# A change to a kernel

A Trainium2 kernel in raw Bass. Each change is traced through the code before it is run; then its result is given, and at the end why.

## The inputs

From the reference program:

~~~python
kernel_name = 'mk_decoder_preln_d1_seqx_r8_1fa57f'
~~~

The reference program's inputs, by name, type and shape:

~~~text
x: float32 [8, 128, 512]
ctx_4096: float32 [8, 128, 512]
mask_BxSxS2_bk0: bool [8, 128, 128]
L0_attn_freqs_cos: float32 [1, 64]
L0_attn_freqs_sin: float32 [1, 64]
L0_attn_wq: float32 [4096, 512]
L0_attn_wk: float32 [1024, 512]
L0_attn_wv: float32 [1024, 512]
L0_attn_wo: float32 [512, 4096]
L0_attn_k_cache: float32 [128, 32, 8, 128]
L0_attn_v_cache: float32 [128, 32, 8, 128]
L0_attn_block_idx: int32 [16]
L0_xattn_position_bias: float32 [32, 128, 128]
L0_xattn_ln_weight: float32 [512]
L0_xattn_w_q: float32 [4096, 512]
L0_xattn_w_k: float32 [4096, 512]
L0_xattn_w_v: float32 [4096, 512]
L0_xattn_w_out: float32 [512, 4096]
L0_ffn_W1: float32 [512, 2048]
L0_ffn_b1: float32 [2048]
L0_ffn_W2: float32 [2048, 512]
L0_ffn_b2: float32 [512]
~~~

## The kernel

This version passes the check below. Parts that the changes do not touch are left out, as marked.

~~~python
from contextlib import ExitStack
import concourse.bass as bass
from concourse import mybir
F32 = mybir.dt.float32
F32R = mybir.dt.float32r
U8 = mybir.dt.uint8
I32 = mybir.dt.int32
ALU = mybir.AluOpType
ACT = mybir.ActivationFunctionType
AX_X = mybir.AxisListType.X
P = 128
B, D = 8, 512
C = D // P
TOK = B * P
HALF = TOK // 2
NH, NKV = 32, 8
REP = NH // NKV
TOPK, BLOCK, NBLK = 16, 32, 128
T = TOPK * BLOCK + P
KT = T // P
KB = T // BLOCK
# ... lines 22 to 24 left out
UNITS = 2 * NH
# ... lines 26 to 29 left out
def decoder_layer(nc, x, ctxT, mask, fcos, fsin, wq, wk, wv, wo, kc, vc, bidx,
                  xbias, lnw, xwq, xwk, xwv, xwo, w1, b1, w2, b2, out):
    with ExitStack() as ctx:
        def sb(stack, name, shape, dt=F32):
            return stack.enter_context(nc.sbuf_tensor(name, shape, dt))
        def pair(stack, name, shape):
            return sb(stack, name + "_hi", shape, F32R), sb(stack, name + "_lo", shape, F32R)
        def sem(name):
# ... lines 38 to 81 stand in the diff
            xwk_raw = sb(ph, "xwk_raw", [P, 2, C, P])
            xwk_hi, xwk_lo = pair(ph, "xwk", [P, 2, C, P])
            xwq_raw = sb(ph, "xwq_raw", [P, 2, C, P])
# ... lines 85 to 91 stand in the diff
            anykey = sb(ph, "anykey", [P, B])
            sb(ph, "shift3", [P, 8])
# ... lines 94 to 100 stand in the diff
                xprob = sb(lo_, "xprob", [P, 2, 4, P])
                xscore = sb(lo_, "xscore", [P, 2, 4, P])
# ... lines 103 to 108 stand in the diff
            w1_hi, w1_lo = pair(ph, "w1", [P, 2, C, P])
            w2_raw = sb(ph, "w2_raw", [P, 2, D])
            w2_hi, w2_lo = pair(ph, "w2", [P, 2, D])
# ... lines 112 to 122 left out
        bank = ctx.enter_context(nc.psum_tensor("bank", [P, 8, 512], F32))
# ... lines 124 to 129 left out
        L = {}
# ... lines 131 to 133 left out
        s_rope = sem("rope_made")
        s_x0T, s_kvmm, s_knew, s_ktr, s_kvev = (sem(n) for n in (
            "x0_transposed", "kv_product", "knew_roped", "knew_transposed", "kv_evacuated"))
        s_wqraw = [sem(f"wqraw_in{i}") for i in range(2)]
        s_woraw = [sem(f"woraw_in{i}") for i in range(2)]
        s_factor, s_xnv = sem("factors_made"), sem("scaled_by_vector")
# ... lines 140 to 147 stand in the diff
        s_xraw = {n: [sem(f"x{n}raw_in{i}") for i in range(2)] for n in ("q", "k", "o", "bias")}
        s_xvraw = sem("xvraw_in")
        c = {n: sem("c_" + n) for n in (
            "qwhi", "qwlo", "kwhi", "kwlo", "vwhi", "vwlo", "owhi", "owlo", "comb", "S", "score", "max", "exp",
            "tr", "pThi", "pTlo", "pv", "ohi", "osum", "oThi", "oTlo", "q", "qhi", "qlo", "k", "khi", "klo", "v", "vhi", "vlo",
            "rinv", "wo", "y", "res")}
        s_w1raw = [sem(f"w1raw_in{i}") for i in range(2)]
        s_w2raw = [sem(f"w2raw_in{i}") for i in range(2)]
        s_b = sem("b2_in")
        s_b1 = sem("b1_in")
        f = {n: sem("f_" + n) for n in (
# ... lines 159 to 165 stand in the diff
        XT_bank, XQ_bank, XK_bank, XV_bank = (bank[:, i, :] for i in (2, 4, 5, 6))
        XO_last = bank[:, 3, :]
        XW_last = [bank[:, i, :] for i in (7, 5, 6, 4)]
        XW_bank = [bank[:, i, :] for i in (7, 7, 7, 4)]
        H_bank = [bank[:, 4 + i, :] for i in range(2)]
        Y_bank = [[bank[:, i, :] for i in banks] for banks in ((6, 7, 0, 1), (2, 3, 6, 7))]
        LN3_bank = (4, 5, 6, 7, 2, 3, 2, 3)
        def unit_of(n):
# ... lines 174 to 184 stand in the diff
            sp.dma_start(rope[:, 0, 0:64], fcos.partition_broadcast(P)).then_inc(s_rope_in, 16)
            sp.dma_start(rope[:, 1, 0:64], fsin.partition_broadcast(P)).then_inc(s_rope_in, 16)
            sp.dma_start(idx_sb[:, :], bidx).then_inc(s_idx_in, 16)
            for b in range(4):
                sp.dma_start(xacc[:, b, :], x[b]).then_inc(s_x[b], 16)
            sp.dma_start(wq_raw[:, 0], wq[0]).then_inc(s_wqraw[0], 16)
# ... lines 191 to 197 left out
            for t in range(TOPK):
# ... lines 199 to 204 left out
                if t == 3:
                    sp.dma_start(wq_raw[:, 1], wq[1]).then_inc(s_wqraw[1], 16)
# ... lines 207 to 209 left out
                             vc[bass.ds(blk, 1)].rearrange("a t n -> (a t) n")).then_inc(s_vcache, 16)
            for h in range(2):
# ... lines 212 to 217 stand in the diff
                h, hp = it * 4 + u // 2, (u // 2) % 2
                if not isinstance(h, int) or h + 3 < NH:
                    sp.wait_ge(a["rot"], h + 2)
                    sp.dma_start(wq_raw[:, (hp + 1) % 2],
                                 wq[bass.ds(h + 3, 1)].rearrange("a p c n -> (a p) c n"))\
                      .then_inc(s_wqraw[(hp + 1) % 2], 16)
                if not isinstance(h, int) or h + 2 < NH:
                    sp.wait_ge(a["wohi"], h + 1)
# ... lines 226 to 247 stand in the diff
            for h in range(2):
                sp.dma_start(bias_sb[:, h], xbias[h]).then_inc(s_xraw["bias"][h], 16)
            sp.dma_start(xwk_raw[:, 1], xwk[1]).then_inc(s_xraw["k"][1], 16)
            sp.dma_start(xwq_raw[:, 1], xwq[1]).then_inc(s_xraw["q"][1], 16)
            sp.wait_ge(a["wo"], LAST1)
# ... lines 253 to 308 left out
        def _(pool):
# ... lines 310 to 318 left out
            def rotate(h, hp, loads):
                pool.wait_ge(s_wqraw[hp], loads)
                if h is not None:
                    pool.wait_ge(a["wqhi"], h)
                    pool.wait_ge(a["wqlo"], h)
# ... lines 324 to 339 stand in the diff
            def split_lo(dst, raw, hi, hi_sem, h, lo_sem):
                pool.wait_ge(hi_sem, h + 1)
# ... lines 342 to 365 stand in the diff
            pool.wait_ge(s_mask, 16)
            g.tensor_scalar(negmask[:, :, :], mask_sb[:, :, :], -NEG, NEG, ALU.mult, ALU.add).then_inc(s_neg, 1)
            def bias_mask(n, slot, half, hp, loads):
                pool.wait_ge(s_xraw["bias"][hp], loads)
                g.tensor_tensor(comb[:, slot], bias_sb[:, hp].unsqueeze(1).to_broadcast([P, 4, P]),
# ... lines 371 to 376 stand in the diff
            def c_step(it, u):
                n = it * 4 + u
                h, hp = it * 2 + u // 2, (u // 2) % 2
                static = isinstance(h, int)
                if not static or n + 2 < UNITS:
                    pool.wait_ge(c["score"], n + 1)
                    h2, half2 = unit_of(n + 2) if static else (h + 1, u % 2)
                    loads = (h2 // 2 + 1 if static else it + (u // 2 + 1) // 2 + 1) * 16
# ... lines 385 to 417 left out
        def _(act):
            s = nc.scalar
            def copy(dst, src):
                return s.activation(dst, src, ACT.Copy)
# ... lines 422 to 430 left out
            def ln_scale(half, tiles):
                act.wait_ge(s_factor, half + 1)
                for b in tiles:
                    s.activation(xn2[:, b, :], xacc[:, b, :], ACT.Identity, bias=nrm[:, 4, b:b + 1],
                                 scale=nrm[:, 6, b:b + 1]).then_inc(L[2, "xn"], 1)
            def second_hi(half, chunks):
                for ch in chunks:
                    act.wait_ge(L[2, "tr"], 4 * half + ch + 1)
                    s.activation(xT_hi[:, ch, half * HALF:(half + 1) * HALF], LN2_bank[half][ch], ACT.Copy,
                                 scale=lnw_sb[:, ch:ch + 1]).then_inc(L[2, "hi"], 1)
# ... lines 441 to 453 left out
            def wq_split(h, hp):
                act.wait_ge(a["rot"], h + 1)
                copy(wq_hi[:, hp], wq_rot[:, :, :]).then_inc(a["wqhi"], 1)
            def raw_split(hi, raw, in_sem, loads, out_sem):
                act.wait_ge(in_sem, loads)
                copy(hi, raw).then_inc(out_sem, 1)
            def k_group(grp, slot):
                copy(K_hi[:, slot].rearrange("p (b t) -> p b t", t=BLOCK), K_all[:, :, grp, :]).then_inc(a["Khi"], 1)
# ... lines 462 to 472 stand in the diff
            first_sqrt(1, slice(0, 1))
            first_sqrt(2, slice(1, 4))
            act.wait_ge(L[1, "tr"], 1)
            copy(x0T[:, :, :], bank[:, ln_bank(1, 0), :].rearrange("p (c n) -> p c n", c=C)).then_inc(s_x0T, 1)
# ... lines 477 to 492 left out
            for i in range(2, 4):
                exps(0, 0, i)
            kv_evac(1)
            act.wait_ge(s_kvev, 4)
# ... lines 497 to 546 stand in the diff
            def xq_evac(n, k, cnt):
                act.wait_ge(c["q"], cnt)
                copy(xq_hi[:, k], XQ_bank).then_inc(c["qhi"], 1)
            def c_exps(n, slot):
                for i in range(4):
                    act.wait_ge(c["max"], n + 1)
                    s.activation(xprob[:, slot, i, :], xscore[:, slot, i, :], ACT.Exp,
                                 bias=negmax[:, slot, i:i + 1], scale=1.0,
                                 accum_out=rowsum[:, slot, i:i + 1]).then_inc(c["exp"], 1)
            def residual(tiles):
                for b in tiles:
                    act.wait_ge(L[2, "xn"], b + 1)
                    s.activation(xacc[:, b, :], xacc[:, b, :], ACT.Identity, bias=nrm[:, 9, b:b + 1],
                                 scale=nrm[:, 8, b:b + 1]).then_inc(c["res"], 1)
            def v_evac(half, j, cnt, src=XV_bank):
# ... lines 562 to 573 stand in the diff
            ln_sqrt(2, 3)
            v_evac(1, 0, 3, V_first[2])
# ... lines 576 to 586 left out
            def c_step(it, u):
# ... lines 588 to 590 left out
                more1, more2 = (not static or n + 1 < UNITS), (not static or n + 2 < UNITS)
# ... lines 592 to 626 left out
            def prob_hi(n):
                act.wait_ge(c["tr"], n + 1)
                copy(xpT[:, :, 0, :], XT_bank.rearrange("p (t n) -> p t n", t=4)).then_inc(c["pThi"], 1)
            def out_hi(n):
                act.wait_ge(c["pv"], n + 1)
                copy(xoT_hi[:, n % 2], XO_last).then_inc(c["oThi"], 1)
# ... lines 633 to 676 left out
        def _(dve):
# ... lines 678 to 732 left out
            def k_rope(m):
                dve.wait_ge(s_kvmm, m + 1)
                src = bank[:, 4 + m % 2, :].rearrange("p (g e n) -> p g e n", g=4, e=2)
# ... lines 736 to 739 left out
                for e in range(2):
                    cos = rope[:, 0, e * 64:(e + 1) * 64].unsqueeze(1).to_broadcast([P, 4, 64])
# ... lines 742 to 748 left out
                v.tensor_tensor(q_lo[:, k], M_bank, q_hi[:, k], ALU.subtract).then_inc(a["qlo"], 1)
            def k_group(grp, slot, cnt):
                dve.wait_ge(a["Khi"], cnt)
                v.tensor_tensor(K_lo[:, slot].rearrange("p (b t) -> p b t", t=BLOCK), K_all[:, :, grp, :],
                                K_hi[:, slot].rearrange("p (b t) -> p b t", t=BLOCK),
                                ALU.subtract).then_inc(a["Klo"], 1)
            def v_group(grp, slot, cnt):
                dve.wait_ge(a["Vhi"], cnt)
                v.tensor_tensor(V_lo[:, slot], V_all[:, :, bass.ds(grp * P, P)] if not isinstance(grp, int)
                                else V_all[:, :, grp * P:(grp + 1) * P],
                                V_hi[:, slot], ALU.subtract).then_inc(a["Vlo"], 1)
            def maxes(n, slot, i):
# ... lines 761 to 769 stand in the diff
                                       xacc[:, 4 * half + i, :], ALU.mult, ALU.add).then_inc(sems["y"], 1)
# ... lines 771 to 786 left out
            k_group(0, 0, 1)
# ... lines 788 to 832 stand in the diff
            ln_stats(0)
# ... lines 834 to 840 stand in the diff
                                xV_hi[:, half, 2 * j:2 * j + 2, :], ALU.subtract).then_inc(c["vlo"], 1)
            def xq_lo_evac(k, cnt):
                dve.wait_ge(c["qhi"], cnt)
                v.tensor_tensor(xq_lo[:, k], XQ_bank, xq_hi[:, k], ALU.subtract).then_inc(c["qlo"], 1)
# ... lines 845 to 860 left out
            def second_outer(half):
# ... lines 862 to 867 left out
                v.scalar_tensor_tensor(nrm[:, 4, sl], meanvar[:, sl, 0], -1.0, nrm[:, 6, sl],
                                       ALU.mult, ALU.mult).then_inc(s_factor, 1)
            def second_lo(half):
                for ch in range(C):
                    dve.wait_ge(L[2, "hi"], 4 * half + ch + 1)
                    cols = slice(half * HALF, (half + 1) * HALF)
# ... lines 874 to 884 stand in the diff
            xk_lo_evac(0, 1)
# ... lines 886 to 888 left out
            v_evac(1, 0, 3, V_first[2])
# ... lines 890 to 944 left out
                    v.tensor_tensor(xq_lo[:, k], XQ_bank, xq_hi[:, k], ALU.subtract).then_inc(c["qlo"], 1)
# ... lines 946 to 980 left out
                v.tensor_tensor(xoT_lo[:, n % 2], XO_last, xoT_hi[:, n % 2], ALU.subtract).then_inc(c["oTlo"], 1)
# ... lines 982 to 1059 left out
        def _(pe):
            t = nc.tensor
            def mm3(dst, w, m, start, stop):
                t.matmul(dst, w[0], m[0], start=start, stop=False)
                t.matmul(dst, w[0], m[1], start=False, stop=False)
                return t.matmul(dst, w[1], m[0], start=False, stop=stop)
# ... lines 1066 to 1098 left out
            def k_transpose(m):
                pe.wait_ge(s_knew, m + 1)
                if m:
                    pe.wait_ge(s_kvev, 3)
# ... lines 1103 to 1117 stand in the diff
                if m == 3:
                    pe.wait_ge(s_kvev, 1)
                pe.wait_ge(s_kvraw[m], 16)
                for ch in range(C):
                    last = t.matmul(bank[:, KV_BANK[m], :], x0T[:, ch, :], kv_raw[:, m, ch, :],
# ... lines 1123 to 1150 left out
            for i in range(2, 4):
                pe.wait_ge(a["exp"], i - 1)
                scores(0, 0, 0, i)
            k_transpose(1)
            def a_out(m, hp, i, M):
# ... lines 1156 to 1225 stand in the diff
                    pe.wait_ge(c["vlo"], cnt)
                for tt in range(2):
                    tok = (4 * half + 2 * j + tt) * P
                    for ch in range(C):
                        last = mm3(dst[:, tt * 2 * P:(tt + 1) * 2 * P], [z[:, ch, tok:tok + P] for z in cT],
                                   [z[:, ch, :] for z in (xwv_hi, xwv_lo)], ch == 0, ch == C - 1)
                last.then_inc(c["v"], 1)
# ... lines 1233 to 1248 left out
            def c_scores(n, k):
                pe.wait_ge(c["qlo"], n + 1)
                pe.wait_ge(c["klo"], n + 1)
                for i in range(4):
                    cols = slice(i * P, (i + 1) * P)
# ... lines 1254 to 1268 stand in the diff
            first_queries(0)
# ... lines 1270 to 1272 left out
            pe.wait_ge(c["vlo"], 3)
# ... lines 1274 to 1467 left out
~~~

## The check

Each version is built for the chip and then run in the instruction-level simulator with its race detector on. The run must end, and the outputs must be finite and agree with the reference within bounds. A version can fail by a data race, a semaphore race, a deadlock, NaN or inf, wrong values, a read of memory that it has not written, or a refusal by the build. The simulator fills memory that was never written with NaN and refuses most reads of bytes that still belong to an earlier tile.

## Change 1, to the kernel above

~~~diff
--- before.py
+++ after.py
@@ -38,44 +38,47 @@
             return ctx.enter_context(nc.semaphore(name))
         xacc = sb(ctx, "xacc", [P, B, D])
         xT_hi, xT_lo = pair(ctx, "xT", [P, C, TOK])
+        WX = 2 * C * P
+        wx_raw = sb(ctx, "wx_raw", [P, WX])
+        wx_hi = sb(ctx, "wx_hi", [P, WX + 128], F32R)
+        wx_lo = sb(ctx, "wx_lo", [P, WX + 128], F32R)
         ident = sb(ctx, "ident", [P, P])
         stats = sb(ctx, "stats", [P, B, 6])
         meanvar = sb(ctx, "meanvar", [P, B, 2])
         nrm = sb(ctx, "nrm", [P, 10, B])
         negmax = sb(ctx, "negmax", [P, 2, 4])
-        rowsum = sb(ctx, "rowsum", [P, 2, 4])
-        rinv = sb(ctx, "rinv", [P, 2, 4])
-        sb(ctx, "shift2", [P, 8])
+        rowsum = sb(ctx, "rowsum", [P, 4, 4])
+        rinv = sb(ctx, "rinv", [P, 4, 4])
+        idx_sb = sb(ctx, "idx_sb", [1, TOPK], I32)
+        sb(ctx, "shift2", [P, 40])
+        wq_raw, wq_hi, wq_lo = (z[:, 0:WX].rearrange("p (a c n) -> p a c n", a=2, c=C)
+                                for z in (wx_raw, wx_hi, wx_lo))
+        xwv_raw = wx_raw[:, :].rearrange("p (c n) -> p c n", c=C)
+        xwv_hi, xwv_lo = (z[:, 64:64 + WX].rearrange("p (c n) -> p c n", c=C) for z in (wx_hi, wx_lo))
         with ExitStack() as ph:
-            sb(ph, "shift1", [P, 80])
+            sb(ph, "shift1", [P, 32])
             K_all = sb(ph, "K_all", [P, KB, NKV, BLOCK])
             V_all = sb(ph, "V_all", [P, KT, NKV * P])
             K_hi, K_lo = pair(ph, "K", [P, 2, T])
             q_hi, q_lo = pair(ph, "q", [P, 2, HALF])
-            wq_raw = sb(ph, "wq_raw", [P, 2, C, P])
-            wq_cos = sb(ph, "wq_cos", [P, C, P])
+            wq_rot = sb(ph, "wq_rot", [P, C, P])
             wq_sin = sb(ph, "wq_sin", [P, C, P])
-            wq_rot = sb(ph, "wq_rot", [P, C, P])
-            wq_hi, wq_lo = pair(ph, "wq", [P, 2, C, P])
-            V_hi, V_lo = pair(ph, "V", [P, 2, KT, P])
             wo_raw = sb(ph, "wo_raw", [P, 2, D])
-            wo_hi, wo_lo = pair(ph, "wo", [P, 2, D])
             rope = sb(ph, "rope", [P, 2, P])
             ropeq = sb(ph, "ropeq", [P, 2, P])
-            idx_sb = sb(ph, "idx_sb", [1, TOPK], I32)
-            sb(ph, "shift5", [P, 112])
+            V_hi, V_lo = pair(ph, "V", [P, 2, KT, P])
+            wo_hi, wo_lo = pair(ph, "wo", [P, 2, D])
             with ExitStack() as pro:
+                knew = sb(pro, "knew", [P, 3, D])
                 kv_raw = sb(pro, "kv_raw", [P, 4, C, D])
-                knew = sb(pro, "knew", [P, 3, D])
                 xn1 = sb(pro, "xn1", [P, B, D])
                 x0T = sb(pro, "x0T", [P, C, P])
             with ExitStack() as lo_:
-                prob = sb(lo_, "prob", [P, 2, 4, T])
-                pT_hi, pT_lo = pair(lo_, "pT", [P, KT, HALF])
+                pT_lo = sb(lo_, "pT_lo", [P, 2, KT, HALF], F32R)
+                pT_hi = sb(lo_, "pT_hi", [P, KT, HALF], F32R)
                 oT_hi, oT_lo = pair(lo_, "oT", [P, HALF])
-                sb(lo_, "ahead3", [P, 64])
-                xwv_raw = sb(lo_, "xwv_raw", [P, C, 2 * P])
-                xwv_hi, xwv_lo = pair(lo_, "xwv", [P, C, 2 * P])
+                probT = sb(lo_, "probT", [P, 2, KB, P])
+                prob = sb(lo_, "prob", [P, 2, T])
         with ExitStack() as ph:
             cT_hi, cT_lo = pair(ph, "cT", [P, C, TOK])
             c_raw = sb(ph, "c_raw", [P, 2, TOK])
@@ -85,7 +88,6 @@
             xwq_hi, xwq_lo = pair(ph, "xwq", [P, 2, C, P])
             bias_sb = sb(ph, "bias_sb", [P, 2, P])
             mask_sb = sb(ph, "mask_sb", [P, B, P], U8)
-            negmask = sb(ph, "negmask", [P, B, P])
             lnw_sb = sb(ph, "lnw_sb", [P, D])
             xwo_raw = sb(ph, "xwo_raw", [P, 2, D])
             xwo_hi, xwo_lo = pair(ph, "xwo", [P, 2, D])
@@ -94,7 +96,6 @@
             comb = sb(ph, "comb", [P, 2, 4, P])
             xq_hi, xq_lo = pair(ph, "xq", [P, 2, HALF])
             xk = sb(ph, "xk", [P, 2, 4, 2, P], F32R)
-            xV_hi, xV_lo = pair(ph, "xV", [P, 2, 4, 2 * P])
             with ExitStack() as pro:
                 xn2 = sb(pro, "xn2", [P, B, D])
             with ExitStack() as lo_:
@@ -103,6 +104,9 @@
                 xpT = sb(lo_, "xpT", [P, 4, 2, P], F32R)
                 xo = sb(lo_, "xo", [P, 2, 4, P])
                 xoT_hi, xoT_lo = pair(lo_, "xoT", [P, 2, HALF])
+                xV_hi, xV_lo = pair(lo_, "xV", [P, 2, 4, 2 * P])
+                sb(lo_, "shift5", [P, 64])
+                negmask = sb(lo_, "negmask", [P, B, P])
         with ExitStack() as ph:
             sb(ph, "shift6", [P, 80])
             w1_raw = sb(ph, "w1_raw", [P, 2, C, P])
@@ -140,8 +144,9 @@
         c_res1 = sem("c_res_half1")
         a_rot1, c_r1, c_s1 = sem("a_rot_products"), sem("c_reciprocal"), sem("c_score_hi")
         a = {n: sem("a_" + n) for n in (
-            "Khi", "Klo", "Vhi", "Vlo", "rot", "wqhi", "wqlo", "wohi", "wolo", "S", "max", "exp", "tr",
+            "Khi", "Klo", "Vhi", "Vlo", "rot", "wqhi", "wqlo", "wohi", "wolo", "S", "max", "exp", "turned",
             "pThi", "pTlo", "pv", "oThi", "oTlo", "q", "qhi", "qlo", "rinv", "wo", "y")}
+        s_pT = [sem(f"pT_in{i}") for i in range(2)]
         s_ctx, s_mask, s_lnw = [sem(f"ctx_in{i}") for i in range(2)], sem("mask_in"), sem("lnw_in")
         s_lasto, s_xb = sem("last_outputs_scaled"), sem("residual_and_bias")
         s_chi, s_clo, s_neg, s_any = sem("ctx_hi_made"), sem("ctx_lo_made"), sem("negmask_made"), sem("anykey_made")
@@ -159,7 +164,8 @@
             "w1hi", "w1lo", "w2hi", "w2lo", "h", "gelu", "hhi", "hlo", "y", "ysum", "sum", "finite", "fin")}
         s_out = sem("out_written")
         S_bank = [bank[:, 2 * i:2 * i + 2, 0:TH] for i in range(2)]
-        T_bank = [bank[:, 4 + i, :] for i in range(2)]
+        W_bank = [bank[:, 4 + i, :] for i in range(2)]
+        W_last = [bank[:, i, :] for i in (0, 1, 2, 4)]
         O_bank, M_bank = bank[:, 6, :], bank[:, 7, :]
         XS_bank = bank[:, 0:2, :].rearrange("p b (t n) -> p (b t) n", t=2)
         XO_bank = bank[:, 2:4, :].rearrange("p b (t n) -> p (b t) n", t=2)
@@ -174,11 +180,16 @@
             last = {UNITS - 4: (NH - 2, 0), UNITS - 3: (NH - 1, 0), UNITS - 2: (NH - 2, 1), UNITS - 1: (NH - 1, 1)}
             return last[n] if n in last else (n // 2, n % 2)
         LN2_bank = [[bank[:, i, :] for i in banks] for banks in ((0, 1, 2, 3), (2, 3, 7, 6))]
-        V_first = [bank[:, i, :] for i in (4, 6, 7, 5)]
+        V_first = [bank[:, i, :] for i in (7, 3, 6, 5)]
         def ln_bank(p, b):
             return LN3_bank[b] if p == 3 else b % 4
         KV_BANK = (4, 5, 4, 6)
         LAST1 = 4 * UNITS
+        TURN = 16 * 16
+        def by_quarter(t):
+            return t.rearrange("p (i t n) -> p i t n", i=4, t=4)
+        def by_token(t):
+            return t.rearrange("p (t i n) -> p i t n", t=4, i=4)
         block = ctx.enter_context(nc.Block())
         @block.sync
         def _(sp):
@@ -212,6 +223,15 @@
                 sp.dma_start(wo_raw[:, h], wo[h]).then_inc(s_woraw[h], 16)
             sp.wait_ge(a["rot"], 1)
             sp.dma_start(wq_raw[:, 0], wq[2]).then_inc(s_wqraw[0], 16)
+            def a_turn(n, it, u):
+                sp.wait_ge(a["turned"], 4 * n + 4)
+                if not isinstance(n, int) or n > 1:
+                    sp.wait_ge(a["pv"], n - 1)
+                for i in range(4):
+                    for j in range(4):
+                        from_ = probT[i * 32:(i + 1) * 32, u % 2].rearrange("p (t j) n -> p t j n", j=4)[:, :, j, :]
+                        sp.dma_start(pT_lo[j * 32:(j + 1) * 32, u % 2, :, i * P:(i + 1) * P].bitcast(F32), from_)\
+                          .then_inc(s_pT[u % 2], 16)
             def a_load(it, u):
                 if u % 2:
                     return
@@ -226,22 +246,35 @@
                     sp.wait_ge(a["wolo"], h + 1)
                     sp.dma_start(wo_raw[:, hp], wo[bass.ds(h + 2, 1)].rearrange("a p n -> (a p) n"))\
                       .then_inc(s_woraw[hp], 16)
+            def c_first(n):
+                if n == UNITS - 6:
+                    sp.wait_ge(a["Vlo"], NH // 2)
+                    for ch in range(2):
+                        sp.dma_start(c_raw[:, ch, :], ctxT[:, ch, :]).then_inc(s_ctx[ch], 16)
+                    sp.wait_ge(a["rot"], NH)
+                    sp.dma_start(xwv_raw[:, :, :], xwv[0]).then_inc(s_xvraw, 16)
+                if UNITS - 4 <= n < UNITS - 2:
+                    ch = n - (UNITS - 6)
+                    sp.wait_ge(s_clo, ch - 1)
+                    sp.dma_start(c_raw[:, ch % 2, :], ctxT[:, ch, :]).then_inc(s_ctx[ch % 2], 16)
+            sp.wait_ge(s_ktr, 2)
+            a_turn(0, 0, 0)
             a_load(0, 0)
-            with sp.Fori(0, 7) as it:
+            for u in range(1, 9):
+                a_turn(u, 0, u)
+                a_load(0, u)
+            with sp.Fori(1, 7) as it:
                 for u in range(1, 9):
+                    a_turn(it * 8 + u, it, u)
                     a_load(it, u)
             for u in range(1, 8):
+                if u == 7:
+                    sp.wait_ge(a["S"], LAST1)
+                    sp.dma_start(xwk_raw[:, 0], xwk[0]).then_inc(s_xraw["k"][0], 16)
+                    sp.dma_start(xwq_raw[:, 0], xwq[0]).then_inc(s_xraw["q"][0], 16)
+                a_turn(56 + u, 7, u)
                 a_load(7, u)
-            for ch in range(C):
-                if ch == 0:
-                    sp.wait_ge(a["Vlo"], NH // 2)
-                    sp.dma_start(xwv_raw[:, :, :], xwv[0]).then_inc(s_xvraw, 16)
-                elif ch >= 2:
-                    sp.wait_ge(s_clo, ch - 1)
-                sp.dma_start(c_raw[:, ch % 2, :], ctxT[:, ch, :]).then_inc(s_ctx[ch % 2], 16)
-            sp.wait_ge(a["S"], LAST1)
-            sp.dma_start(xwk_raw[:, 0], xwk[0]).then_inc(s_xraw["k"][0], 16)
-            sp.dma_start(xwq_raw[:, 0], xwq[0]).then_inc(s_xraw["q"][0], 16)
+                c_first(56 + u)
             sp.dma_start(mask_sb[:, :, :], mask).then_inc(s_mask, 16)
             for ch in range(C):
                 sp.dma_start(lnw_sb[:, ch:ch + 1], lnw[ch * P:(ch + 1) * P].rearrange("(p a) -> p a", a=1)).then_inc(s_lnw, 16)
@@ -324,16 +357,17 @@
                 cos = ropeq[:, 0, :].unsqueeze(1).to_broadcast([P, C, P])
                 src = wq_raw[:, hp]
                 half = P // 2
-                g.tensor_tensor(wq_cos[:, :, :], src, cos, ALU.mult)
+                g.tensor_tensor(wq_rot[:, :, :], src, cos, ALU.mult)
                 for e in range(2):
                     s_ = ropeq[:, 1, e * half:(e + 1) * half].unsqueeze(1).to_broadcast([P, C, half])
                     last = g.tensor_tensor(wq_sin[:, :, e * half:(e + 1) * half],
                                            src[:, :, (1 - e) * half:(2 - e) * half], s_, ALU.mult)
                 return last
-            def split_wq(h, hp, loads, first=False):
+            def rotate_wq(h, hp, loads, first=False):
                 rotate(None if first else h, hp, loads).then_inc(a_rot1, 1)
                 pool.wait_ge(a_rot1, h + 1)
-                g.tensor_tensor(wq_rot[:, :, :], wq_cos[:, :, :], wq_sin[:, :, :], ALU.add).then_inc(a["rot"], 1)
+                g.tensor_tensor(wq_rot[:, :, :], wq_rot[:, :, :], wq_sin[:, :, :], ALU.add).then_inc(a["rot"], 1)
+            def low_wq(h, hp):
                 pool.wait_ge(a["wqhi"], h + 1)
                 pool.wait_ge(a["rot"], h + 1)
                 g.tensor_tensor(wq_lo[:, hp], wq_rot[:, :, :], wq_hi[:, hp], ALU.subtract).then_inc(a["wqlo"], 1)
@@ -342,24 +376,38 @@
                 g.tensor_tensor(dst, raw, hi, ALU.subtract).then_inc(lo_sem, 1)
             pool.wait_ge(s_rope, 1)
             for h in range(2):
-                split_wq(h, h, 16, first=(h == 0))
+                rotate_wq(h, h, 16, first=(h == 0))
+                low_wq(h, h)
             split_lo(wo_lo[:, 0], wo_raw[:, 0], wo_hi[:, 0], a["wohi"], 0, a["wolo"])
+            rotate_wq(2, 0, 32)
             def a_step(it, u):
+                n = it * 8 + u
                 h, hp = it * 4 + u // 2, (u // 2) % 2
-                if u % 2 == 0 and (not isinstance(h, int) or h + 2 < NH):
-                    split_wq(h + 2, hp, (it * 2 + u // 4 + 2) * 16)
-                if u % 2 == 1 and (not isinstance(h, int) or h + 1 < NH):
-                    split_lo(wo_lo[:, 1 - hp], wo_raw[:, 1 - hp], wo_hi[:, 1 - hp], a["wohi"], h + 1, a["wolo"])
-                if isinstance(h, int) and UNITS - 6 <= it * 8 + u < UNITS - 2:
-                    ch = it * 8 + u - (UNITS - 6)
+                static = isinstance(n, int)
+                if not static or n:
+                    for j in range(KT):
+                        pool.wait_ge(a["pThi"], KT * n - KT + j + 1)
+                        g.tensor_tensor(pT_lo[:, (u - 1) % 2, j, :], pT_lo[:, (u - 1) % 2, j, :].bitcast(F32),
+                                        pT_hi[:, j, :], ALU.subtract).then_inc(a["pTlo"], 1)
+                if u % 2 == 0:
+                    if not static or h + 2 < NH:
+                        low_wq(h + 2, hp)
+                    if not static or 0 < h < NH:
+                        split_lo(wo_lo[:, hp], wo_raw[:, hp], wo_hi[:, hp], a["wohi"], h, a["wolo"])
+                elif not static or h + 3 < NH:
+                    rotate_wq(h + 3, 1 - hp, (it * 2 + (u // 2 + 1) // 2 + 2) * 16)
+                if static and UNITS - 5 <= n < UNITS - 1:
+                    ch = n - (UNITS - 5)
                     split_lo(cT_lo[:, ch, :], c_raw[:, ch % 2, :], cT_hi[:, ch, :], s_chi, ch, s_clo)
-            a_step(0, 0)
-            with pool.Fori(0, 7) as it:
+            for u in range(9):
+                a_step(0, u)
+            with pool.Fori(1, 7) as it:
                 for u in range(1, 9):
                     a_step(it, u)
-            for u in range(1, 8):
+            for u in range(1, 9):
                 a_step(7, u)
-            split_lo(xwv_lo[:, :, :], xwv_raw[:, :, :], xwv_hi[:, :, :], c["vwhi"], 0, c["vwlo"])
+                if u == 6:
+                    split_lo(xwv_lo[:, :, :], xwv_raw[:, :, :], xwv_hi[:, :, :], c["vwhi"], 0, c["vwlo"])
             for h in range(2):
                 split_lo(xwk_lo[:, h], xwk_raw[:, h], xwk_hi[:, h], c["kwhi"], h, c["kwlo"])
                 split_lo(xwq_lo[:, h], xwq_raw[:, h], xwq_hi[:, h], c["qwhi"], h, c["qwlo"])
@@ -371,6 +419,7 @@
                                 negmask[:, 4 * half:4 * half + 4, :], ALU.add).then_inc(c["comb"], 1)
             pool.wait_ge(s_neg, 1)
             pool.wait_ge(s_factor, 1)
+            pool.wait_ge(a["wo"], LAST1)
             for n in range(2):
                 bias_mask(n, n, n, 0, 16)
             split_lo(xwo_lo[:, 0], xwo_raw[:, 0], xwo_hi[:, 0], c["owhi"], 0, c["owlo"])
@@ -462,11 +511,13 @@
             def v_group(grp, slot):
                 copy(V_hi[:, slot], V_all[:, :, bass.ds(grp * P, P)] if not isinstance(grp, int)
                      else V_all[:, :, grp * P:(grp + 1) * P]).then_inc(a["Vhi"], 1)
-            def exps(n, slot, i):
+            def exps(n, u, i):
                 act.wait_ge(a["max"], 4 * n + i + 1)
-                s.activation(prob[:, slot, i, :].rearrange("p (a t) -> p a t", a=2), S_bank[i % 2], ACT.Exp,
-                             bias=negmax[:, slot, i:i + 1], scale=1.0,
-                             accum_out=rowsum[:, slot, i:i + 1]).then_inc(a["exp"], 1)
+                if not isinstance(n, int) or 4 * n + i > 1:
+                    act.wait_ge(a["turned"], 4 * n + i - 1)
+                s.activation(prob[:, i % 2, :].rearrange("p (a t) -> p a t", a=2), S_bank[i % 2], ACT.Exp,
+                             bias=negmax[:, u % 2, i:i + 1], scale=1.0,
+                             accum_out=rowsum[:, u % 4, i:i + 1]).then_inc(a["exp"], 1)
             def q_evac(n, k, cnt):
                 act.wait_ge(a["q"], cnt)
                 copy(q_hi[:, k], M_bank).then_inc(a["qhi"], 1)
@@ -497,50 +548,62 @@
             act.wait_ge(s_vcache, 16 * TOPK)
             v_group(0, 0)
             raw_split(wo_hi[:, 0], wo_raw[:, 0], s_woraw[0], 16, a["wohi"])
+            def out_hi(m):
+                act.wait_ge(a["pv"], m + 1)
+                copy(by_token(oT_hi[:, :]), by_quarter(O_bank)).then_inc(a["oThi"], 1)
             def a_step(it, u):
                 n, k = it * 8 + u, u % 2
                 h, hp = it * 4 + u // 2, (u // 2) % 2
                 static = isinstance(n, int)
                 more1, more2 = (not static or n + 1 < UNITS), (not static or n + 2 < UNITS)
-                if not (static and n == 0):
-                    act.wait_ge(a["pv"], n)
-                    copy(oT_hi[:, :], O_bank).then_inc(a["oThi"], 1)
-                for j in range(KT):
+                def prob_hi(j):
+                    if static and n == 0:
+                        return
                     if j == 0:
-                        if more1:
-                            exps(n + 1, 1 - k, 0)
-                        if more2:
-                            act.wait_ge(a["q"], n + 3)
-                            copy(q_hi[:, k], M_bank).then_inc(a["qhi"], 1)
-                    if static and n == UNITS - 1 and j == 3:
-                        raw_split(xwv_hi[:, :, :], xwv_raw[:, :, :], s_xvraw, 16, c["vwhi"])
-                        for h_ in range(2):
-                            raw_split(xwk_hi[:, h_], xwk_raw[:, h_], s_xraw["k"][h_], 16, c["kwhi"])
-                            raw_split(xwq_hi[:, h_], xwq_raw[:, h_], s_xraw["q"][h_], 16, c["qwhi"])
-                    act.wait_ge(a["tr"], KT * n + j + 1)
-                    copy(pT_hi[:, j, :], T_bank[j % 2 if k == 0 else (j + 1) % 2]).then_inc(a["pThi"], 1)
-                    if 0 < j < 4 and more1:
-                        exps(n + 1, 1 - k, j)
-                if k == 0 and (not static or h + 2 < NH):
-                    wq_split(h + 2, hp)
-                if k == 1 and (not static or h + 1 < NH):
-                    raw_split(wo_hi[:, 1 - hp], wo_raw[:, 1 - hp], s_woraw[1 - hp],
-                              (it * 2 + (u // 2 + 1) // 2 + 1) * 16, a["wohi"])
-                if u % 4 == 0 and (not static or n // 4 + 1 < UNITS // 4):
-                    k_group(it + (u // 4 + 1) // 2, (u // 4 + 1) % 2)
-                    v_group(it + (u // 4 + 1) // 2, (u // 4 + 1) % 2)
-                if static and UNITS - 6 <= n < UNITS - 2:
-                    ch = n - (UNITS - 6)
+                        act.wait_ge(s_pT[(u - 1) % 2], (it * 4 + (u - 1) // 2 + 1) * TURN)
+                        if not static or n > 1:
+                            act.wait_ge(a["pv"], n - 1)
+                    copy(pT_hi[:, j, :], pT_lo[:, (u - 1) % 2, j, :].bitcast(F32)).then_inc(a["pThi"], 1)
+                if not static or n > 1:
+                    out_hi(n - 2)
+                for j in range(4):
+                    for t_ in ((0,), (1,), (2, 3), (4,))[j]:
+                        prob_hi(t_)
+                    if more1:
+                        exps(n + 1, u + 1, j)
+                    if j == 1 and more2:
+                        act.wait_ge(a["q"], n + 3)
+                        copy(q_hi[:, k], M_bank).then_inc(a["qhi"], 1)
+                    if j == 2 and k == 0:
+                        if not static or h + 2 < NH:
+                            wq_split(h + 2, hp)
+                        if not static or 0 < h < NH:
+                            raw_split(wo_hi[:, hp], wo_raw[:, hp], s_woraw[hp], (it * 2 + u // 4 + 1) * 16, a["wohi"])
+                if u % 2 == 1 and (not static or n // 4 + 1 < UNITS // 4):
+                    pair_ = (it + (u // 4 + 1) // 2, (u // 4 + 1) % 2)
+                    last_ = static and n // 4 + 2 == UNITS // 4
+                    if u % 4 == 1:
+                        k_group(*pair_)
+                    if u % 4 == (1 if last_ else 3):
+                        v_group(*pair_)
+                if static and UNITS - 5 <= n < UNITS - 1:
+                    ch = n - (UNITS - 5)
                     act.wait_ge(s_ctx[ch % 2], 16 * (ch // 2 + 1))
                     copy(cT_hi[:, ch, :], c_raw[:, ch % 2, :]).then_inc(s_chi, 1)
-            a_step(0, 0)
-            with act.Fori(0, 7) as it:
+            for u in range(9):
+                a_step(0, u)
+            with act.Fori(1, 7) as it:
                 for u in range(1, 9):
                     a_step(it, u)
-            for u in range(1, 8):
+            for u in range(1, 9):
                 a_step(7, u)
-            act.wait_ge(a["pv"], UNITS)
-            copy(oT_hi[:, :], O_bank).then_inc(a["oThi"], 1)
+                if u == 6:
+                    raw_split(xwv_hi[:, :, :], xwv_raw[:, :, :], s_xvraw, 16, c["vwhi"])
+            for h_ in range(2):
+                raw_split(xwk_hi[:, h_], xwk_raw[:, h_], s_xraw["k"][h_], 16, c["kwhi"])
+                raw_split(xwq_hi[:, h_], xwq_raw[:, h_], s_xraw["q"][h_], 16, c["qwhi"])
+                if h_ == 0:
+                    out_hi(UNITS - 1)
             def k_evac(n, k, cnt):
                 act.wait_ge(c["k"], cnt)
                 copy(xk[:, k, :, 0, :], XK_bank.rearrange("p (t n) -> p t n", t=4)).then_inc(c["khi"], 1)
@@ -562,12 +625,11 @@
                 act.wait_ge(c["v"], cnt)
                 copy(xV_hi[:, half, 2 * j:2 * j + 2, :],
                      src.rearrange("p (t n) -> p t n", t=2)).then_inc(c["vhi"], 1)
+            v_evac(0, 0, 1, V_first[0])
             ln_sqrt(2, 1)
-            v_evac(0, 0, 1, V_first[0])
+            v_evac(0, 1, 2, V_first[1])
             ln_sqrt(2, 2)
-            ln_scale(0, range(3))
-            v_evac(0, 1, 2, V_first[1])
-            ln_scale(0, (3,))
+            ln_scale(0, range(4))
             k_evac(0, 0, 1)
             act.wait_ge(s_lnw, 16 * C)
             second_hi(0, range(4))
@@ -761,9 +823,16 @@
                 dve.wait_ge(a["S"], 4 * n + i + 1)
                 v.tensor_reduce(negmax[:, slot, i:i + 1], S_bank[i % 2], mybir.AxisListType.XY, ALU.max,
                                 negate=True).then_inc(a["max"], 1)
+            def turn(n, it, u, i):
+                dve.wait_ge(a["exp"], 4 * n + i + 1)
+                if i == 0 and (not isinstance(n, int) or n > 1):
+                    dve.wait_ge(s_pT[u % 2], (it * 4 + u // 2) * TURN)
+                v.transpose(probT[:, u % 2, :, i * 32:(i + 1) * 32],
+                            prob[:, i % 2, :].rearrange("p (j n) -> p j n", n=32)).then_inc(a["turned"], 1)
             def out_lo(n):
                 dve.wait_ge(a["oThi"], n)
-                v.tensor_tensor(oT_lo[:, :], O_bank, oT_hi[:, :], ALU.subtract).then_inc(a["oTlo"], 1)
+                v.tensor_tensor(by_token(oT_lo[:, :]), by_quarter(O_bank), by_token(oT_hi[:, :]), ALU.subtract)\
+                 .then_inc(a["oTlo"], 1)
             def accumulate(sems, m, k, half, i, M, cnt):
                 dve.wait_ge(sems["wo"], 4 * m + i + 1)
                 v.scalar_tensor_tensor(xacc[:, 4 * half + i, :], M, rinv[:, k, i:i + 1],
@@ -788,45 +857,49 @@
             k_rope(1)
             for i in range(2):
                 maxes(0, 0, i)
+            turn(0, 0, 0, 0)
             q_lo_evac(1, 2)
-            for i in range(2, 4):
-                maxes(0, 0, i)
+            maxes(0, 0, 2)
+            turn(0, 0, 0, 1)
+            maxes(0, 0, 3)
+            turn(0, 0, 0, 2)
             v_group(0, 0, 1)
             def a_step(it, u):
                 n, k = it * 8 + u, u % 2
                 static = isinstance(n, int)
                 more1, more2 = (not static or n + 1 < UNITS), (not static or n + 2 < UNITS)
-                first = static and n == 0
-                for j in range(KT):
-                    if j < 4 and more1:
+                here, outs = (not static or n < UNITS), (not static or n > 1)
+                if here:
+                    turn(n, it, u, 3)
+                if outs:
+                    out_lo(n - 1)
+                if here:
+                    v.reciprocal(rinv[:, u % 4, :], rowsum[:, u % 4, :]).then_inc(a["rinv"], 1)
+                for j in range(4):
+                    if more1:
                         maxes(n + 1, 1 - k, j)
-                    if j == 0:
-                        if not first:
-                            out_lo(n)
-                        dve.wait_ge(a["exp"], 4 * n + 4)
-                        v.reciprocal(rinv[:, k, :], rowsum[:, k, :]).then_inc(a["rinv"], 1)
-                        if u % 2 == 1 and (not static or n // 4 + 1 < UNITS // 4):
-                            pair_ = (it + (u // 4 + 1) // 2, (u // 4 + 1) % 2, it * 2 + u // 4 + 2)
-                            last_ = static and n // 4 + 2 == UNITS // 4
-                            if u % 4 == 1:
-                                k_group(*pair_)
-                            if u % 4 == (1 if last_ else 3):
-                                v_group(*pair_)
-                        if more2:
-                            dve.wait_ge(a["qhi"], n + 3)
-                            v.tensor_tensor(q_lo[:, k], M_bank, q_hi[:, k], ALU.subtract).then_inc(a["qlo"], 1)
-                    elif not first:
-                        if j == 1:
-                            dve.wait_ge(a["rinv"], n)
-                        accumulate(a, n - 1, 1 - k, 1 - k, j - 1, M_bank, None)
-                    dve.wait_ge(a["pThi"], KT * n + j + 1)
-                    v.tensor_tensor(pT_lo[:, j, :], T_bank[j % 2 if k == 0 else (j + 1) % 2], pT_hi[:, j, :],
-                                    ALU.subtract).then_inc(a["pTlo"], 1)
-            a_step(0, 0)
-            with dve.Fori(0, 7) as it:
+                    if j == 1 and more2:
+                        dve.wait_ge(a["qhi"], n + 3)
+                        v.tensor_tensor(q_lo[:, k], M_bank, q_hi[:, k], ALU.subtract).then_inc(a["qlo"], 1)
+                    if outs:
+                        if j == 0:
+                            dve.wait_ge(a["rinv"], n - 1)
+                        accumulate(a, n - 2, (u + 2) % 4, k, j, W_bank[j % 2], None)
+                    if more1 and j < 3:
+                        turn(n + 1, it, u + 1, j)
+                if u % 2 == 1 and (not static or n // 4 + 1 < UNITS // 4):
+                    pair_ = (it + (u // 4 + 1) // 2, (u // 4 + 1) % 2, it * 2 + u // 4 + 2)
+                    last_ = static and n // 4 + 2 == UNITS // 4
+                    if u % 4 == 1:
+                        k_group(*pair_)
+                    if u % 4 == (1 if last_ else 3):
+                        v_group(*pair_)
+            for u in range(9):
+                a_step(0, u)
+            with dve.Fori(1, 7) as it:
                 for u in range(1, 9):
                     a_step(it, u)
-            for u in range(1, 8):
+            for u in range(1, 9):
                 a_step(7, u)
             dve.wait_ge(a["rinv"], UNITS)
             dve.wait_ge(a["y"], LAST1 - 4)
@@ -834,7 +907,7 @@
             out_lo(UNITS)
             def last_attention(tiles):
                 for i in tiles:
-                    accumulate(a, UNITS - 1, 1, 1, i, bank[:, i, :], None)
+                    accumulate(a, UNITS - 1, 3, 1, i, W_last[i], None)
             def v_evac(half, j, cnt, src=XV_bank):
                 dve.wait_ge(c["vhi"], cnt)
                 v.tensor_tensor(xV_lo[:, half, 2 * j:2 * j + 2, :], src.rearrange("p (t n) -> p t n", t=2),
@@ -874,11 +947,11 @@
                     v.scalar_tensor_tensor(xT_lo[:, ch, cols], LN2_bank[half][ch], lnw_sb[:, ch:ch + 1],
                                            xT_hi[:, ch, cols], ALU.mult, ALU.subtract).then_inc(L[2, "lo"], 1)
             second_variance(0)
+            v_evac(0, 0, 1, V_first[0])
             second_inner(0)
-            v_evac(0, 0, 1, V_first[0])
+            v_evac(0, 1, 2, V_first[1])
             second_outer(0)
             last_attention(range(4))
-            v_evac(0, 1, 2, V_first[1])
             dve.wait_ge(a["y"], LAST1)
             ln_stats(1)
             second_variance(1)
@@ -1103,15 +1176,14 @@
                 for g_ in range(4):
                     last = t.transpose(bank[:, 6, g_ * P:(g_ + 1) * P], knew[:, 2, g_ * P:(g_ + 1) * P], ident[:, :])
                 last.then_inc(s_ktr, 1)
-            def queries(m, h, hp, half, meanwhile=None):
+            def queries(m, h, hp, half, chunks=range(C)):
                 pe.wait_ge(a["wqlo"], h + 1)
                 cols = slice(half * HALF, (half + 1) * HALF)
-                for ch in range(C):
+                for ch in chunks:
                     last = mm3(M_bank, [z[:, hp, ch, :] for z in (wq_hi, wq_lo)], [z[:, ch, cols] for z in xT],
                                ch == 0, ch == C - 1)
-                    if ch == 0 and meanwhile:
-                        meanwhile()
-                last.then_inc(a["q"], 1)
+                if C - 1 in chunks:
+                    last.then_inc(a["q"], 1)
             def kv_product(m):
                 if m == 2:
                     pe.wait_ge(s_knew, 1)
@@ -1156,70 +1228,52 @@
                 last = mm3(M, [z[:, i * P:(i + 1) * P] for z in (oT_hi, oT_lo)],
                            [z[:, hp, :] for z in (wo_hi, wo_lo)], True, True)
                 last.then_inc(a["wo"], 1)
+            def pv(m, it, u, j):
+                if j == 0:
+                    if not isinstance(m, int) or m:
+                        pe.wait_ge(a["oTlo"], m)
+                    if u % 4 == 0:
+                        pe.wait_ge(a["Vlo"], it * 2 + u // 4 + 1)
+                pe.wait_ge(a["pTlo"], KT * m + j + 1)
+                last = mm3(O_bank, [z[:, (u // 4) % 2, j, :] for z in (V_hi, V_lo)],
+                           [pT_hi[:, j, :], pT_lo[:, u % 2, j, :]], j == 0, j == KT - 1)
+                if j == KT - 1:
+                    last.then_inc(a["pv"], 1)
+            def head_out(m, h, hp, i, M):
+                if i == 0:
+                    pe.wait_ge(a["oTlo"], m + 1)
+                    pe.wait_ge(a["wolo"], h + 1)
+                if not isinstance(m, int) or 4 * m + i > 1:
+                    pe.wait_ge(a["y"], 4 * m + i - 1)
+                a_out(m, hp, i, M)
             def a_step(it, u):
                 n, k = it * 8 + u, u % 2
                 h = it * 4 + u // 2
                 static = isinstance(n, int)
                 more1, more2 = (not static or n + 1 < UNITS), (not static or n + 2 < UNITS)
-                first = static and n == 0
-                ks = (u // 4) % 2
-                for j in range(KT):
-                    if j < 4 and more1:
+                values_, outs = (not static or n > 0), (not static or n > 1)
+                for j in range(4):
+                    if more1:
                         if j == 0:
                             pe.wait_ge(a["qlo"], n + 2)
                             if u % 4 == 3:
                                 pe.wait_ge(a["Klo"], it * 2 + u // 4 + 2)
                         pe.wait_ge(a["exp"], 4 * n + 4 + j - 1)
                         scores(n + 1, 1 - k, ((u + 1) // 4) % 2, j)
-                    if j == 0:
-                        def late_pv():
-                            pv(n - 1, 1 - k, ((u - 1) // 4) % 2, KT - 1, it, u - 1)
-                        if not first and not more2:
-                            late_pv()
-                        if more2:
-                            if first:
-                                pe.wait_ge(a["qlo"], 2)
-                            elif not static or n > 1:
-                                pe.wait_ge(a["y"], 4 * n - 4)
-                            queries(n + 2, h + 1, ((u + 2) // 2) % 2, k, None if first else late_pv)
-                    if j == 0:
-                        pe.wait_ge(a["exp"], 4 * n + 4)
-                    if not (first and j < 2):
-                        pe.wait_ge(a["pTlo"], KT * n + j - 1)
-                    for i in range(4):
-                        last = t.transpose(T_bank[j % 2 if k == 0 else (j + 1) % 2][:, i * P:(i + 1) * P],
-                                           prob[:, k, i, j * P:(j + 1) * P], ident[:, :])
-                    last.then_inc(a["tr"], 1)
-                    if j and not first:
-                        if j == 1:
-                            pe.wait_ge(a["oTlo"], n)
-                            pe.wait_ge(a["qlo"], min(n + 3, UNITS) if static else n + 3)
-                            if k == 1:
-                                pe.wait_ge(a["wolo"], h + 1)
-                        else:
-                            pe.wait_ge(a["y"], 4 * n - 4 + j - 1)
-                        a_out(n - 1, ((u - 1) // 2) % 2, j - 1, M_bank)
-                    if j:
-                        pv(n, k, ks, j - 1, it, u)
-            def pv(n, k, ks, j, it, u):
-                if j == 0:
-                    if not isinstance(n, int) or n:
-                        pe.wait_ge(a["oTlo"], n)
-                    if u % 4 == 0:
-                        pe.wait_ge(a["Vlo"], it * 2 + u // 4 + 1)
-                pe.wait_ge(a["pTlo"], KT * n + j + 1)
-                last = mm3(O_bank, [z[:, ks, j, :] for z in (V_hi, V_lo)], [z[:, j, :] for z in (pT_hi, pT_lo)],
-                           j == 0, j == KT - 1)
-                if j == KT - 1:
-                    last.then_inc(a["pv"], 1)
+                    if more2 and j < 2:
+                        queries(n + 2, h + 1, ((u + 2) // 2) % 2, k, (2 * j, 2 * j + 1))
+                    if outs:
+                        head_out(n - 2, h - 1, ((u - 2) // 2) % 2, j, W_bank[j % 2])
+                    if values_:
+                        for t_ in ((), (0,), (1, 2), (3, 4))[j]:
+                            pv(n - 1, it, u - 1, t_)
             for u in range(9):
                 a_step(0, u)
             with pe.Fori(1, 7) as it:
                 for u in range(1, 9):
                     a_step(it, u)
-            for u in range(1, 8):
+            for u in range(1, 7):
                 a_step(7, u)
-            pv(UNITS - 1, 1, 1, KT - 1, 7, 7)
             cT = (cT_hi, cT_lo)
             def values(half, j, cnt, dst=XV_bank):
                 if cnt is not None:
@@ -1254,15 +1308,26 @@
                     t.matmul(XS_bank[:, i, :], xq_hi[:, k, cols], xk[:, k, i], start=True, stop=False)
                     last = t.matmul(XS_bank[:, i, :], xq_lo[:, k, cols], xk[:, k, i], start=False, stop=True)
                 last.then_inc(c["S"], 1)
+            n = UNITS - 1
+            for i in range(4):
+                head_out(n - 2, (n - 2) // 2, ((n - 2) // 2) % 2, i, W_bank[i % 2])
             pe.wait_ge(s_clo, C)
             pe.wait_ge(c["vwlo"], 1)
             values(0, 0, None, V_first[0])
-            pe.wait_ge(a["oTlo"], UNITS)
+            for j in range(KT):
+                pv(n - 1, 7, 6, j)
+            pe.wait_ge(a["exp"], LAST1)
+            values(0, 1, None, V_first[1])
             for i in range(4):
-                a_out(UNITS - 1, 1, i, bank[:, i, :])
-            values(0, 1, None, V_first[1])
+                head_out(n - 1, (n - 1) // 2, ((n - 1) // 2) % 2, i, W_bank[i % 2])
+            for j in range(KT):
+                pv(n, 7, 7, j)
+            pe.wait_ge(a["y"], LAST1 - 4)
             c_keys(0, 0, 0)
+            for i in range(4):
+                head_out(n, n // 2, (n // 2) % 2, i, W_last[i])
             pe.wait_ge(a["y"], LAST1)
+            pe.wait_ge(c["vlo"], 2)
             second_transpose(0)
             values(1, 0, None, V_first[2])
             pe.wait_ge(c["vlo"], 1)
~~~

### Trace

1. Hunks in order.
- Allocation: wq and xwv now share `wx_raw/hi/lo` at kernel level. `rowsum` and `rinv` get 4 slots. `wq_cos` goes, and `wo_raw` moves up behind `wq_sin`. pT_lo has two slots, and `probT` is new. xV and negmask move into the inner stack of phase 2.
- Semaphores: "tr" becomes "turned", and `s_pT[2]` is new. Banks: `W_bank` 4/5, `W_last` 0, 1, 2, 4, `V_first` 7, 3, 6, 5.
- SP: `a_turn` issues 16 DMAs per unit. `c_first` spreads the context loads. The mask load follows the last turn.
- Pool: makes pTlo, and splits rotation from the low part. Act: `exps`, `prob_hi`, `out_hi`, new tail. DVE: `turn`, accumulation two units late. PE: transposes removed, pv one unit late, outputs two late, new tail.

2. Space, in bytes. Kernel level: 16384 + 32768 + 4096 + 9216 + 512 + 192 + 64 + 320 + 32 + 64 + 64 + 64 + 160 = 63936. Phase 1: shift1 128, K_all 20480, V_all 20480, K 10240, q 8192, rot and sin 4096, wo_raw 4096, rope and ropeq 2048, V 10240, wo 8192, which makes 88192. Inner: pT_lo 20480, pT_hi 10240, oT 4096, probT 20480, prob 5120, which makes 60416. The total is 212544. The Trainium skill's SBUF page gives 224 KiB less 16 KiB, 212992. It fits by a few hundred bytes. Phase 2 is 63936 + 102464 + 45312 = 211712, which also fits.

3. Is the new transpose right? `v.transpose` works in 32x32 blocks: query 32a+y, key 32j+x goes to partition 32a+x, block j, column 32i+y. The DMA takes quarter a and block 4t+j to partitions 32j.., slot t, columns 128a + 32i + y. O_bank columns are thus (a, i, y). `by_quarter(O_bank)` into `by_token(oT_hi)` puts them at 128i + 32a + y, the token order. The values are right.

4. Do the turn counts match? 16 DMAs of 16 make TURN = 256 per unit. Act at n=1 waits s_pT[0] >= (0+0+1)*256, which is unit 0. At it=3, u=5 (n=29) it waits for unit 28: (12+2+1)=15 turns of parity 0, and units 0..28 even number 15. At n=64 (it=7, u=8) it is (28+3+1)=32 turns of parity 1, correct. DVE before n=9 asks 4 turns: units 1, 3, 5, 7. Unit n+2's DMAs start only after turn(n+2), which waited for unit n's full count, so no wait mixes two turns.

5. Slot reuse. `a_turn(n)` waits pv >= n-1, so unit n-2 has left pT_lo[n%2]. Act writes pT_hi for unit n-1 after pv >= n-1, so unit n-2 has been multiplied. Pool waits pThi per chunk before rewriting pT_lo in place, and PE waits pTlo. Prob slot i%2 is guarded by `turned >= 4n+i-1`. Rinv has four slots and is used two units late. These hold.

6. Is wx overwritten too early? xwv_raw waits rot >= 32, after the last read of wq_raw. xwv_hi is written after Act's step 62. At step 61 Act waited q >= 64, so PE has finished with wq_hi and wq_lo. This closes.

7. Do the context loads deadlock? At n=58 SP waits Vlo 16, produced in DVE step 57. At n=60 it waits s_clo >= 1 and at n=61 s_clo >= 2, from Pool steps 59 and 60, which need only turns already issued. S >= 256 before a_turn(63) needs exps of unit 63 and the pv of unit 61, both fed by earlier turns. It progresses.

8. Which phase 1 bytes lie under each phase 2 load? Offsets are from the common base.
- Phase 1: K_hi/K_lo 41088-51328, q 51328-59520, wq_rot 59520-61568, wq_sin to 63616, wo_raw 63616-67712. wo_raw[:,1] is 65664-67712.
- Phase 2: cT to 32768, c_raw to 40960, xwk_raw to 45056, xwk to 53248, xwq_raw to 57344, xwq to 65536, bias_sb 65536-66560, mask_sb 66560-67584, lnw_sb from 67584.
The xwk and xwq loads of half 0 lie on K and q, guarded by S >= 256. The mask, however, lies wholly on wo_raw[:,1], bias_sb mostly does, and lnw's first columns touch its end. Before the change, wo_raw lay elsewhere: offset 66560 fell in wq_sin.

9. Who last reads wo_raw[:,1]? Head 31 is split at n=62 (u=6, h=31, hp=1). Act does `raw_split(wo_hi[:, hp]...)` at j == 2. Pool does `split_lo(wo_lo[:, hp], wo_raw[:, hp], wo_hi[:, hp], ...)` after its five pTlo chunks of unit 61, and this makes wolo 32. Is `sp.dma_start(mask_sb...)` ordered after that Pool read? SP's last waits:
- S >= 256: PE step 62, whose head_out(60) needs only wolo 31.
- turned >= 256: DVE turn(63, 3), needing exp 256. Act issues that exps after its own wo split, which covers the Act read only.
- pv >= 62: unit 61, needing pTlo 310, which Pool finishes before starting the wo split.
- s_clo >= 2: Pool step 60.
- a_load(7, 6) has h=31, so `h + 2 < NH` is false and no wolo wait is made. c_first(62) and c_first(63) do nothing.
None reaches wolo 32. PE asks for wolo 32 only in head_out of unit 62, in its tail. SP's `wait_ge(a["wo"], LAST1)` stands after the mask, lnw, bias and second-half weight loads. So the mask DMA write and the Pool read of wo_raw[:,1] are unordered.

10. Other tail overlaps. xV_hi over probT: Act waited the turn of unit 63. negmask over prob: Pool has pThi 320. comb over wo_hi/wo_lo: Pool waits `a["wo"]` LAST1. c_keys uses xwk after its split. These close.

11. Weighing. Counts, layout and values agree. The fault is the unordered pair of step 9: SP's DMA into mask_sb (then lnw and bias) against Pool's last low split of wo_raw[:,1]. Pool would usually finish first, so values might survive, but nothing orders the two and a race detector should report it. The forecast is a data race.

Verdict before the run: it fails with a data race (chance of passing: 24 in 100).

### Result

The version failed with a data race.

~~~text
RaceCondition: Single-core race (core 0)
WRITE(mask_sb) without proper synchronization with prior op READ(wo_raw) which is Pool instruction #512, but this WRITE is only synchronized with Pool instructions through #511. The current op is SDMA packets on HWDGE queue of SP (qSPDynamicHW) engines 0,1,2,3,4,5,6,7,8,9,10,11,12,13,14,15 (#1142 on engine 0).
Prior Instruction I-1744 :  PL TensorTensor wait:S[a_wohi]>=32 out=[dt.float32r@wo_lo_set+512:[[1024, 128], [1, 512]]] in=[dt.float32@wo_raw_set+512:[[1024, 128], [1, 512]], dt.float32r@wo_hi_set+512:[[1024, 128], [1, 512]]] op=AluOpType.subtract  update:S[a_wolo]++1
Current Instruction I-896 :  SP DMACopy out=[dt.uint8@mask_sb_set:[[1024, 128], [1, 1024]]] in=[dt.uint8@in_mask_set:[[1024, 128], [1, 1024]]] queue=qSPDynamicHW mode=Copy oob_is_err=True cce_op=AluOpType.bypass single_packet=False ant_dge_precooked=True  update:S[mask_in]+=16
~~~

## Trying a fix

Step 9 found this pair: Pool #512 is the last split_lo reading wo_raw[:,1] and raising wolo to 32, while SP's waits reach only Pool #511. A wait for wolo at NH before the mask load also covers the lnw and bias loads behind it.

~~~diff
--- before.py
+++ after.py
@@ -276,4 +276,5 @@
                 a_load(7, u)
                 c_first(56 + u)
+            sp.wait_ge(a["wolo"], NH)
             sp.dma_start(mask_sb[:, :, :], mask).then_inc(s_mask, 16)
             for ch in range(C):
~~~

The wait makes Pool's last read of wo_raw[:,1] precede the mask write. Act's read comes earlier, because Pool waits for wohi 32. Pool reaches the split on turns SP has already issued, so no cycle forms, and 32 heads give exactly 32 increments. No space changes. The remaining risk is an overlap or bank conflict in the left-out tail that this race hid; the printed tail shows none. Chance of passing: 82 in 100.

The patched version passed the check.

The run confirms the patch under this check; the patched version was not run on a chip. It cures the fault: the mask DMA is issued only after Pool's last low split has completed, and the lnw and bias loads queue behind the same wait. It gives up only the freedom of these loads, and of SP's later ones such as `xwk_raw[:, 1]` and `xwq_raw[:, 1]`, to start before that split. No run tested the bias and lnw overlaps separately.

## Why change 1 failed

A DMA queue may reuse an earlier phase's bytes only after a wait, an explicit drain or a barrier that covers, directly or through other waits, the last accesses to them by every engine's compute, the issuing engine's own included. The rule comes from the hardware: the Trainium skill's DMA page says the issuing sequencer does any semaphore wait before dispatch, and the SDMA engines wait on none.

In the kernel before the change, bytes 66560-67584 lay in `wq_sin`. Its last use precedes rot and wqlo 32, hence the queries and scores behind `sp.wait_ge(a["S"], LAST1)`. Moving `wo_raw` ended that cover.

Without the added wait, a chip could overwrite weights before Pool reads them and spoil head 31's low part. Harm is possible, though not run.

The trace in hindsight. The trace's forecast was right, and step 9 decided it. Its words that PE asks for wolo 32 "only in head_out of unit 62" are false: head_out of unit 63 also has h = 31 and makes the same wait. Both stand in PE's tail, so the finding holds. Step 8 leaves out that the load of `xwk_raw[:, 0]` also takes the last 128 bytes of `V_all`, 40960-41088, which SP's wait for Vlo 16 covers. Step 8's offsets recount correctly, as do the totals 212544 and 211712, and the turn counts 15 and 32.

Step 11's "Pool would usually finish first" is a guess about timing that no run shows. The patched version passed, which settles, for this check, the doubts over the block transpose, slot reuse, `wx_raw` sharing and deadlock. Step 8's bias and lnw overlaps are the same fault.

To carry over. When a change moves a buffer within memory that a later phase reuses, recompute which later tiles fall on it, and check that each load's issuing queue has waited, directly or through other waits, for the last access by every engine and DMA, since a wait covering Act's read need not cover Pool's read of the same bytes.
